# A change to a kernel

A Trainium2 kernel in raw Bass. Each change is traced through the code before it is run; then its result is given, and at the end why.

## The inputs

From the reference program:

~~~python
kernel_name = 'mk_decoder_postln_d2_seqx_r4_aec3b8'
~~~

The reference program's inputs, by name, type and shape:

~~~text
x: float32 [32, 128, 256]
ctx_1024: float32 [32, 128, 256]
mask_BxS2_bk0: bool [32, 128]
L0_attn_a_param: float32 [256]
L0_attn_w_in: float32 [8, 32, 32]
L0_attn_b_in: float32 [8, 32]
L0_attn_w_a: float32 [8, 32, 32]
L0_attn_b_a: float32 [8, 32]
L0_xattn_Wq: float32 [256, 256]
L0_xattn_Wk: float32 [256, 256]
L0_xattn_Wv: float32 [256, 256]
L0_ffn_wg: float32 [256, 8]
L0_ffn_w1: float32 [8, 256, 1024]
L0_ffn_b1: float32 [8, 1024]
L0_ffn_w2: float32 [8, 1024, 256]
L0_ffn_b2: float32 [8, 256]
L1_attn_wq: float32 [256, 2, 128]
L1_attn_wk: float32 [256, 2, 128]
L1_attn_wv: float32 [256, 2, 128]
L1_attn_wo: float32 [2, 128, 256]
L1_xattn_Wq: float32 [256, 256]
L1_xattn_bq: float32 [256]
L1_xattn_Wk: float32 [256, 256]
L1_xattn_bk: float32 [256]
L1_xattn_Wv: float32 [256, 256]
L1_xattn_bv: float32 [256]
L1_xattn_Wo: float32 [256, 256]
L1_xattn_bo: float32 [256]
L1_ffn_hasher_w: float32 [32, 256]
L1_ffn_keys: float32 [64, 32]
L1_ffn_values_down: float32 [64, 256, 32]
L1_ffn_values_up: float32 [64, 32, 256]
L1_ffn_scale: float32 [1]
~~~

## The kernel

This version passes the check below. Parts that the changes do not touch are left out, as marked.

~~~python
from contextlib import ExitStack
import numpy as np
import concourse.bass as bass
from concourse import mybir
F32 = mybir.dt.float32
BF16 = mybir.dt.bfloat16
F32R = mybir.dt.float32r
I32 = mybir.dt.int32
U8 = mybir.dt.uint8
ALU = mybir.AluOpType
ACT = mybir.ActivationFunctionType
AX = mybir.AxisListType.X
P = 128
B, S, D = 32, 128, 256
NC_ = D // P
UB = 2
T = UB * S
UNITS = B // UB
# ... lines 19 to 25 left out
GAMMA, THETA, SCALE_BASE = 0.96875, 10000.0, 512.0
# ... lines 27 to 29 left out
def constants():
# ... lines 31 to 34 left out
    scale = (scale_vec[None, :] ** (pos / f(SCALE_BASE))[:, None]).astype(f)
# ... lines 36 to 104 left out
class Unit:
    def __init__(self, i, c, m=2):
        self.i, self.c, self.m = i, c, m
        self.fixed = isinstance(i, int)
    @property
    def n(self):
        return self.c if self.fixed else self.i * self.m + self.c
    def div(self, k):
        return self.c // k if self.fixed else self.i * (self.m // k) + self.c // k
    @property
    def p(self):
        return self.c % 2
    def back(self, k):
        return Unit(self.i, self.c - k, self.m)
    def at(self, k, count):
        u = self.back(k)
        return u if not u.fixed or 0 <= u.n < count else None
# ... lines 122 to 131 left out
def done(eng, sem, u, per=1):
    if u.fixed and u.n < 0:
        return
    eng.wait_ge(sem, (u.n + 1) * per)
def landed(eng, sems, u, per=1):
    if u.fixed and u.n < 0:
        return
    eng.wait_ge(sems[u.p], (u.div(2) + 1) * (16 * per))
# ... lines 140 to 143 left out
def decoder(nc, a, where, out):
    ctx = ExitStack()
    with ctx:
# ... lines 147 to 155 left out
        def bank(k):
            return psum[:, k, :]
# ... lines 158 to 173 left out
        def table(name):
            at, n = where[name]
            return const[:, at:at + n]
# ... lines 177 to 181 left out
        w.update({n: sb(n, [P, NC_, D]) for n in ("L1_xattn_Wq", "L1_xattn_Wo")})
# ... lines 183 to 185 left out
        VEC_ROWS = 10 + E0 * HID0 // P
        vec_rows = sb("vec_rows", [VEC_ROWS, P])
        vec = sb("vec", [P, VEC_ROWS])
        V_A, V_BIN, V_BQ, V_BK, V_B1 = 0, 2, 6, 8, 10
# ... lines 190 to 193 left out
        kb_par = sb("kb_par", [P, 2, NC_])
        bv2_b = sb("bv2_b", [P, UB * D])
        bo_b = sb("bo_b", [P, D])
# ... lines 197 to 199 left out
        arena_x = Arena(nc, -(-nc.sbuf_base // 32) * 32, sb("arena_x", [P, ARENA_X]), ARENA_X)
# ... lines 201 to 203 left out
        mask_key = sb("mask_key", [P, B])
# ... lines 205 to 301 left out
        def setup_scalar(act):
# ... lines 303 to 306 left out
            nc.scalar.activation(sp_tmp[:, 0, :], vec[:, V_A:V_A + 2], ACT.Abs).then_inc(s_act_setup, 1)
            act.wait_ge(s_act_setup, 1)
            nc.scalar.activation(sp_tmp[:, 1, :], sp_tmp[:, 0, :], ACT.Exp, scale=-1.0).then_inc(s_act_setup, 1)
            act.wait_ge(s_act_setup, 2)
            nc.scalar.activation(sp_tmp[:, 2, :], sp_tmp[:, 1, :], ACT.Ln, bias=1.0).then_inc(s_act_setup, 1)
# ... lines 312 to 317 left out
        def setup_vector(dve):
# ... lines 319 to 321 left out
            nc.vector.tensor_copy(vec[:, :], bank(7)[:, 0:VEC_ROWS]).then_inc(s_vec, 1)
            dve.wait_ge(s_vec, 1)
            nc.vector.tensor_scalar(hgate_b[:, :], vec[:, V_BIN:V_BIN + 4], 0.5, None, ALU.mult).then_inc(s_setup, 1)
# ... lines 325 to 327 left out
            nc.vector.tensor_copy(mask_key[:, :], bank(6)[:, 0:B]).then_inc(s_mask, 1)
# ... lines 329 to 337 left out
        def setup_tables(dve):
            dve.wait_ge(s_tables, 16)
            nc.vector.tensor_scalar(kb_par[:, 0, :], vec[:, V_BK:V_BK + 2], table("even_heads"), None,
                                    ALU.mult).then_inc(s_setup, 1)
            nc.vector.tensor_scalar(kb_par[:, 1, :], vec[:, V_BK:V_BK + 2], table("odd_heads"), None,
                                    ALU.mult).then_inc(s_setup, 1)
            nc.vector.tensor_copy(causal_bf[:, :], table("causal")).then_inc(s_setup, 1)
# ... lines 345 to 380 left out
        def to_feature(dst, src):
            for c in range(NC_):
                for b in range(UB):
                    ins = nc.tensor.transpose(dst[:, c * T + b * S:c * T + (b + 1) * S],
                                              src[:, b, c * P:(c + 1) * P], ident)
            return ins
        def project_features(dst, name, src):
            for m in range(NC_):
                for c in range(NC_):
                    ins = nc.tensor.matmul(dst[:, m * T:(m + 1) * T], w[name][:, c, m * P:(m + 1) * P],
                                           src[:, c, :], start=(c == 0), stop=(c == NC_ - 1))
            return ins
# ... lines 393 to 398 left out
        def chunks(ap):
            return ap.rearrange("p (c t) -> p c t", c=NC_)
# ... lines 401 to 414 left out
        def carry(pool, k):
            nc.gpsimd.tensor_tensor(pool_cell[:, k:k + 1], pool_cell[:, 7:8], pool_cell[:, 7:8], ALU.add)
# ... lines 417 to 473 left out
        def a_tensor(pe):
# ... lines 475 to 483 left out
            def step(t):
# ... lines 485 to 515 left out
                if u4:
# ... lines 517 to 520 left out
                    project(bank(5), "L0_xattn_Wk", A["cF"][:, u4.p], par=True).then_inc(a_k, 1)
# ... lines 522 to 528 left out
                if u4:
                    done(pe, a_x1F, u4)
                    done(pe, a_qp, u4.back(1), 2)
                    project(bank(4), "L0_xattn_Wq", A["x1F"][:, u4.p], par=True).then_inc(a_q, 1)
                if u6:
                    done(pe, a_x2, u6)
                    done(pe, a_x2F, u6.back(1))
                    to_feature(bank(0), A["x2"][:, u6.p]).then_inc(aT_x2, 1)
                if u3:
                    done(pe, a_x1, u3)
                    to_feature(bank(1), A["x1"][:, u3.p]).then_inc(aT_x1, 1)
# ... lines 540 to 557 left out
                if u3:
# ... lines 559 to 561 left out
                    to_feature(bank(3), A["cx"][:, u3.p]).then_inc(aT_c, 1)
                if u0:
                    landed(pe, a_in, u0)
                    done(pe, a_thx, u0.back(1))
                    to_feature(bank(2), A["x"][:, u0.p]).then_inc(aT_x, 1)
# ... lines 567 to 572 left out
        def a_scalar(act):
            act.wait_ge(s_setup, N_DECAY)
            act.wait_ge(a_init, 2)
            def step(t):
                u0, u1, u2, u3, u4, u6 = (t.at(k, UNITS) for k in (0, 1, 2, 3, 4, 6))
                if u2:
                    done(act, a_min, u2)
                    done(act, a_mg, u2.back(2))
                    nc.scalar.activation(A["m"][:, u2.p], A["a"][:, u2.p], ACT.Square, scale=0.5).then_inc(a_sq, 1)
                    done(act, a_sq, u2)
                    nc.scalar.activation(A["m"][:, u2.p], A["m"][:, u2.p], ACT.Sqrt, bias=0.25,
                                         scale=-1.0).then_inc(a_rt, 1)
                if u1:
                    done(act, a_gate, u1)
                    for c in range(NC_):
                        ins = nc.scalar.activation(A["tha"][:, u1.p, c, :], bank(3)[:, c * T:(c + 1) * T], ACT.Tanh,
                                                   bias=hgate_b[:, 2 + c:3 + c], scale=0.5)
                    ins.then_inc(a_tha, 1)
                    done(act, a_g1, u1.back(2))
                    for c in range(NC_):
                        ins = nc.scalar.activation(A["thx"][:, u1.p, c, :], bank(2)[:, c * T:(c + 1) * T], ACT.Tanh,
                                                   bias=hgate_b[:, c:c + 1], scale=0.5)
# ... lines 595 to 598 left out
                    for c in range(NC_):
                        ins = nc.scalar.activation(A["a"][:, u1.p, c, :], A["tha"][:, u1.p, c, :], ACT.Exp,
                                                   bias=ndecay[:, c:c + 1], scale=ndecay[:, c:c + 1])
                    ins.then_inc(a_dec, 1)
                    done(act, a_u, u1.back(2))
                    for c in range(NC_):
                        ins = nc.scalar.activation(seq(A["inv"][:, u1.p, c, :])[:, :, 1:S],
                                                   seq(A["tha"][:, u1.p, c, :])[:, :, 0:S - 1], ACT.Exp,
                                                   bias=pdecay[:, c:c + 1], scale=pdecay[:, c:c + 1])
                    ins.then_inc(a_inv, 1)
                if u6:
                    done(act, aT_x2, u6)
                    done(act, a_logit, u6.back(2))
                    nc.scalar.activation(A["x2F"][:, u6.p], chunks(bank(0)), ACT.Copy).then_inc(a_x2F, 1)
                if u3:
                    done(act, aT_x1, u3)
                    done(act, a_q, u3.back(2))
                    nc.scalar.activation(A["x1F"][:, u3.p], chunks(bank(1)), ACT.Copy).then_inc(a_x1F, 1)
                if u6:
                    done(act, a_logit, u6)
                    nc.scalar.activation(logits[:, bass.ds(u6.n * UB, UB), :],
                                         bank(7)[:, 256:256 + UB * E0].rearrange("p (b e) -> p b e", e=E0),
                                         ACT.Copy).then_inc(a_lg, 1)
                if u4:
                    done(act, a_v, u4)
                    done(act, a_ret, u4.back(2))
                    nc.scalar.activation(A["v"][:, u4.p], seqs(bank(6)), ACT.Copy).then_inc(a_vs, 1)
                if u3:
# ... lines 627 to 629 left out
                    nc.scalar.activation(A["cF"][:, u3.p], chunks(bank(3)), ACT.Copy).then_inc(a_cF, 1)
                if u0:
                    done(act, aT_x, u0)
                    done(act, a_r1, u0.back(2))
                    nc.scalar.activation(A["xF"][:, u0.p], chunks(bank(2)), ACT.Copy).then_inc(a_xF, 1)
# ... lines 635 to 851 left out
        def r_ranks(pe):
            pe.wait_ge(r_v, RV_ONEHOT)
            oh = R["oh"].rearrange("p c b e -> p (c b e)")
            nc.tensor.matmul(bank(0), table("before"), oh, start=True, stop=True)
            nc.tensor.matmul(bank(1), table("ones"), oh, start=True, stop=True).then_inc(r_rank, 1)
# ... lines 857 to 866 left out
        KV_FIRST = 9
# ... lines 868 to 870 left out
        def kv_project(pe, u):
            landed4(pe, kv_in, u)
            done(pe, kv_s, u.back(2), 2)
            project_features(bank(2 + 2 * u.p), "L1_xattn_Wk", KV["cF"][:, u.c % 4])
            project_rows(bank(3 + 2 * u.p), "L1_xattn_Wv", KV["cF"][:, u.c % 4]).then_inc(kv_p, 1)
        def kv_tensor(pe):
# ... lines 877 to 879 left out
            for n in range(1, KV_FIRST):
                kv_project(pe, Unit(0, n, 4))
# ... lines 882 to 890 left out
        def kv_scalar(act):
            def step(u):
                done(act, kv_p, u)
                landed4(act, kv_st, u.back(4))
                nc.scalar.activation(KV["kv"][:, u.c % 4, 0], bank(2 + 2 * u.p), ACT.Copy).then_inc(kv_s, 1)
                nc.scalar.activation(KV["kv"][:, u.c % 4, 1], bank(3 + 2 * u.p), ACT.Copy).then_inc(kv_s, 1)
            for n in range(KV_FIRST):
                step(Unit(0, n, 4))
        def r_sync(sp):
# ... lines 900 to 903 left out
            def step(t):
# ... lines 905 to 907 left out
                if u2:
                    done(sp, kv_s, u2, 2)
                    sp.dma_start(kv_d[u2.n], KV["kv"][:, u2.c % 4]).then_inc(kv_st[u2.c % 4], 16)
            for n in range(KV_FIRST + 2):
                step(Unit(0, n, 4))
# ... lines 913 to 949 left out
        def m_gpsimd(pool):
# ... lines 951 to 953 left out
            for n in range(TILES):
                u = Unit(0, n)
                done(pool, m_T, u.back(2))
                for q in range(MS):
                    at = n * MS + q
                    nc.gpsimd.indirect_dma_start(
                        out=M["x"][:, u.p, q, :], out_offset=None, in_=x2_d.rearrange("b s d -> (b s) d"),
                        in_offset=bass.IndirectOffsetOnAxis(ap=slot_row[:, at:at + 1], axis=0),
# ... lines 962 to 973 left out
        def m_tensor(pe):
            pe.wait_ge(kv_s, 2 * KV_FIRST)
            def step(t):
# ... lines 977 to 996 left out
                if u0:
                    landed(pe, m_in, u0, MS)
# ... lines 999 to 1014 left out
        def m_scalar(act):
            def step(t):
                u = t.at(1, TILES)
                if u:
                    if u.c % 2 == 0:
                        act.wait_ge(m_b1, u.div(2) + 1)
                    for m in range(HC):
# ... lines 1022 to 1026 left out
                        nc.scalar.activation(M["hr"][:, m % 4, :], bank(2 + m % 4), ACT.Relu,
                                             bias=b1_e[:, (u.c // 2) % 2, m:m + 1]).then_inc(m_hs, 1)
                        if m == 0:
                            done(act, m_yp, u.back(1))
                        nc.scalar.activation(M["h"][:, 0, m, :], bank(2 + m % 4), ACT.Relu,
                                             bias=b1_e[:, (u.c // 2) % 2, m:m + 1]).then_inc(m_hh, 1)
                u0 = t.at(0, TILES)
                if u0:
                    done(act, m_T, u0)
                    done(act, m_hp, u0.back(2), HC)
                    for c in range(NC_):
                        nc.scalar.activation(M["xF"][:, u0.p, 0, c, :], bank(c), ACT.Copy).then_inc(m_xh, 1)
# ... lines 1039 to 1051 left out
        def m_vector(dve):
            def step(t):
                u = t.at(1, TILES)
                if u:
                    v = u.back(-2)
                    more = not (v.fixed and v.n >= TILES)
                    if u.c % 2 == 0:
                        done(dve, m_hs, u.back(3), HC)
                        nc.vector.tensor_scalar(b1_e[:, (u.c // 2) % 2, :],
                                                vec[:, bass.ds(u.div(2) * HC + V_B1, HC)], 0.0, None,
# ... lines 1062 to 1077 left out
                if u:
                    done(dve, m_yp, u)
                    landed(dve, m_st, u.back(2))
                    for k in range(2):
                        nc.vector.tensor_tensor(M["y"][:, u.p, 2 * k:2 * k + 2, :], seqs(bank(6 + k)),
                                                b2_b[:, bass.ds(u.div(2), 1), :].broadcast_to([P, 2, D]),
                                                ALU.add).then_inc(m_y, 1)
            for k in range(M_BEFORE, 2 * PIECES):
                split_piece(dve, Unit(0, 0), k // PIECES, k % PIECES)
# ... lines 1087 to 1098 left out
        C = {}
        for n in ("x2", "v", "x4"):
# ... lines 1101 to 1130 left out
        KV_REST = UNITS - KV_FIRST
        arena_x.reset(9216)
        KV["cF_rest"] = arena_x.take([P, KV_REST, NC_, T])
        arena_x.reset(13312)
        KV["kv_rest"] = arena_x.take([P, 4, 2, NC_ * T])
        kr_in, kr_st = [sem(f"kr_in_{k}") for k in range(KV_REST)], [sem(f"kr_st_{k}") for k in range(4)]
# ... lines 1137 to 1140 left out
        def kv_rest_tensor(pe):
            for k in range(KV_REST):
                pe.wait_ge(kr_in[k], 16)
                done(pe, kr_s, Unit(0, k - 2), 2)
                project_features(bank(4 + 2 * (k % 2)), "L1_xattn_Wk", KV["cF_rest"][:, k])
                project_rows(bank(5 + 2 * (k % 2)), "L1_xattn_Wv", KV["cF_rest"][:, k]).then_inc(kr_p, 1)
            pe.wait_ge(kr_s, 2 * KV_REST)
        def kv_rest_scalar(act):
            for k in range(KV_REST):
                act.wait_ge(kr_p, k + 1)
                landed4(act, kr_st, Unit(0, k - 4, 4))
                for j in range(2):
                    nc.scalar.activation(KV["kv_rest"][:, k % 4, j], bank(4 + 2 * (k % 2) + j),
                                         ACT.Copy).then_inc(kr_s, 1)
                act.wait_ge(kr_s, 2 * (k + 1))
                act.dma_start(kv_d[KV_FIRST + k], KV["kv_rest"][:, k % 4]).then_inc(kr_st[k % 4], 16)
        def c_sync(sp):
            def step(t):
                if t.fixed and t.n < 2:
                    for k in ((0, 1), range(2, KV_REST))[t.n]:
# ... lines 1161 to 1166 left out
                if u:
                    done(sp, c_x4, u)
                    sp.dma_start(x4_u[u.n], C["x4"][:, u.p]).then_inc(c_st[u.p], 16)
                if t.fixed and t.n == 0:
                    sp.dma_start(X["mask_u8"], a["mask"].rearrange("(a b) s -> a (b s)", a=1)
                                 .broadcast_to([P, B * S])).then_inc(x_mask_in, 16)
                if t.fixed and t.n == UNITS:
                    for k in range(4):
                        sp.wait_ge(kr_st[k], 16 * ((KV_REST + 3 - k) // 4))
                    for k in range(E_EARLY):
                        e_load(sp, Unit(0, k, 4))
# ... lines 1178 to 1190 left out
        def ln_result(act, u, src, dst, stats, sems):
            done(act, sems[2], u, 2)
            for b in range(UB):
                ins = nc.scalar.activation(dst[:, b, :], src[:, b, :], ACT.Identity, scale=stats[:, b, 8:9],
                                           bias=stats[:, b, 11:12])
            ins.then_inc(sems[3], 1)
        def c_gpsimd(pool):
# ... lines 1198 to 1200 left out
            def step(t):
# ... lines 1202 to 1204 left out
                if u:
                    landed(pool, c_y, u.back(2), 4)
                    nc.gpsimd.tensor_copy(c_idx_t[:, u.p], slot_g[:, :, bass.ds(u.n * UB, UB)]).then_inc(c_idx, 1)
                    done(pool, c_idx, u)
                    carry(pool, 2)
                    done(pool, c_mix, u.back(2), 2)
                    carry(pool, 3)
                    for k in range(TOP0):
                        for b in range(UB):
                            nc.gpsimd.indirect_dma_start(
                                out=C["y"][:, u.p, k, b, :], out_offset=None, in_=y_d,
                                in_offset=bass.IndirectOffsetOnAxis(ap=c_idx_t[:, u.p, k, b:b + 1], axis=0),
                                ).then_inc(c_y[u.p], 16)
                if u0:
                    root_and_shift(pool, u0, C_st3, ln3)
# ... lines 1220 to 1225 stand in the diff
        def c_tensor(pe):
            kv_rest_tensor(pe)
            def project(u, k, name, s_out, read):
                for r in read:
# ... lines 1230 to 1235 left out
            def step(t):
                u1, u2, u3 = (t.at(k, UNITS) for k in (2, 3, 4))
                if u1:
                    done(pe, c_x3, u1)
                    done(pe, c_x3F, u1.back(1))
                    to_feature(bank(0), C["x3"][:, u1.c % 4]).then_inc(c_x3T, 1)
# ... lines 1242 to 1250 left out
                if u2:
# ... lines 1252 to 1259 left out
                    for b in range(UB):
                        for h in range(H1):
                            n = b * H1 + h
                            ins = nc.tensor.matmul(bank(4)[:, n * S:(n + 1) * S],
                                                   C["q"][:, u2.p, h, b * S:(b + 1) * S],
# ... lines 1265 to 1270 stand in the diff
                    done(pe, c_pTs, u3)
                    done(pe, c_vs, u3)
                    done(pe, c_os, u3.back(1))
                    for b in range(UB):
# ... lines 1275 to 1286 left out
                if u3:
                    done(pe, c_r4, u3.back(1))
                    done(pe, c_os, u3)
                    for b in range(UB):
                        for h in range(H1):
# ... lines 1292 to 1297 stand in the diff
            def step(t):
                u0, u1, u2, u3, u4 = (t.at(k, UNITS) for k in (1, 2, 3, 4, 5))
                if u1:
                    done(act, c_x3T, u1)
                    done(act, c_v, u1.back(1))
                    nc.scalar.activation(C["x3F"], chunks(bank(0)), ACT.Copy).then_inc(c_x3F, 1)
                if u3:
                    done(act, c_pT, u3)
                    done(act, c_o, u3.back(1))
                    nc.scalar.activation(C["pT"], heads(bank(5)), ACT.Copy).then_inc(c_pTs, 1)
                if u4:
                    landed(act, c_st, u4.back(2))
                    ln_result(act, u4, C["r4"], C["x4"][:, u4.p], C_st4, ln4)
                if u1:
                    done(act, c_q, u1)
                    done(act, c_S, u1.back(2))
                    nc.scalar.activation(C["q"][64:P, u1.p], bank(1)[64:P, :].rearrange("p (h t) -> p h t", h=H1),
                                         ACT.Copy).then_inc(c_q2, 1)
                if u3:
                    done(act, c_o, u3)
                    done(act, c_wo, u3.back(1))
                    nc.scalar.activation(C["oF"], chunks(bank(6)), ACT.Copy).then_inc(c_os, 1)
                if u2:
                    done(act, c_sub, u2)
                    done(act, c_pT, u2.back(2))
                    done(act, c_sum, u2.back(2))
                    for n in range(UB * H1):
                        ins = nc.scalar.activation(C["e"][:, u2.p, n, :], heads(bank(4))[:, n, :], ACT.Exp,
# ... lines 1326 to 1331 stand in the diff
                    nc.scalar.activation(C["k"][64:P], bank(2)[64:P, :].rearrange("p (h t) -> p h t", h=H1),
                                         ACT.Copy).then_inc(c_k2, 1)
                if u0:
                    done(act, c_r4, u0.back(4))
                    ln_result(act, u0, C["r"], C["x3"][:, u0.c % 4], C_st3, ln3)
                if u2:
                    done(act, c_sum, u2)
                    for n in range(UB * H1):
                        ins = nc.scalar.activation(C["e"][:, u2.p, n, :], C["e"][:, u2.p, n, :], ACT.Copy,
                                                   scale=C["rec"][:, n:n + 1])
                    ins.then_inc(c_p, 1)
                if u1:
# ... lines 1344 to 1349 stand in the diff
                s3 = heads(src)
                d3, t3 = heads(dst.rearrange("p h t -> p (h t)")), heads(t2.rearrange("p h t -> p (h t)"))
                def tb(name, lo, hi):
                    return table(name)[lo:hi, None, :].broadcast_to([hi - lo, UB * H1, S])
                nc.vector.tensor_tensor(d3[0:64], s3[0:64], tb("rope_cos", 0, 64), ALU.mult)
                nc.vector.tensor_tensor(t3[0:32], s3[32:64], tb("rope_sin", 32, 64), ALU.mult)
                nc.vector.tensor_tensor(t3[32:64], s3[0:32], tb("rope_sin", 0, 32), ALU.mult).then_inc(s_t, 1)
            def mix(u, k):
                for b in range(UB):
                    ins = nc.vector.scalar_tensor_tensor(
                        C["r"][:, b, :], C["y"][:, u.p, k, b, :], gates[:, k, bass.ds(u.n * UB + b, 1)],
                        C["x2"][:, u.p, b, :] if k == 0 else C["r"][:, b, :], ALU.mult, ALU.add)
                ins.then_inc(c_mix, 1)
            def step(t):
# ... lines 1364 to 1372 left out
                if u0:
                    landed(dve, c_in, u0)
                    landed(dve, c_y, u0, 4)
# ... lines 1376 to 1396 left out
                    done(dve, c_S, u1.back(1))
                    done(dve, c_kr, u1.back(1))
                    rope_products(bank(2), C["k"], C["t2k"], c_kt)
                if u2:
# ... lines 1401 to 1406 stand in the diff
        add("tensor", c_tensor)
        add("scalar", c_scalar)
        add("vector", c_vector)
        arena_x.reset()
        VW = 2 * HD
        X = {}
        X["x4"] = arena_x.take([P, 2, UB, D])
        X["kv"] = arena_x.take([P, 2, 2, NC_ * T])
        X["x4F"] = arena_x.take([P, NC_, T])
        X["mask_u8"] = arena_x.take([P, B * S // 4]).bitcast(U8)
        X["q"] = arena_x.take([P, 2, NC_, T])
        X["k"] = arena_x.take([P, 2, 2, NC_ * T])
        X["mask"] = arena_x.take([P, T]).bitcast(BF16).rearrange("p (u t) -> p u t", u=2)
        X["mask_key"] = arena_x.take([P, 2, UB])
# ... lines 1421 to 1423 left out
        X["xb"] = arena_x.take([P, 4, UB, D])
# ... lines 1425 to 1431 left out
        x_mask_in, x_mask, x_mkey = sem("x_mask_in"), sem("x_mask"), sem("x_mkey")
        X_st = sb("X_st", [P, UB, 10])
        x_in, x_st = sem2("x_in"), sem2("x_st")
        x_xT, x_q, x_S, x_mxT, x_less, x_pv, x_wo = (
            sem("x_" + n) for n in ("xT", "q", "S", "mxT", "less", "pv", "wo"))
        x_xF, x_qs, x_ks, x_ex, x_mT = (
            sem("x_" + n) for n in ("xF", "qs", "ks", "ex", "mT"))
        x_vs, x_mx, x_rec, x_at, x_r, x_xb, x_one = (
            sem("x_" + n) for n in ("vs", "mx", "rec", "at", "r", "xb", "one"))
# ... lines 1441 to 1443 left out
        def seq_done(eng, s, u, b, per=1, k=None):
            if u.fixed and u.n < 0:
                return
            if b < 0:
                u, b = u.back(1), b + 2
                if u.fixed and u.n < 0:
                    return
            eng.wait_ge(s, u.n * (2 * per) + (b * per + (per if k is None else k)))
        E_EARLY = 2
        def e_load(sp, u):
            done(sp, x_xb, u.back(2))
            done(sp, x_xT, u.back(2))
            landed(sp, c_st, u)
            sp.dma_start(X["x4"][:, u.p], x4_u[u.n]).then_inc(x_in[u.p], 16)
            done(sp, x_ks, u.back(2), 4)
            done(sp, x_vs, u.back(2))
            sp.dma_start(X["kv"][:, u.p], kv_d[u.n]).then_inc(x_in[u.p], 16)
# ... lines 1461 to 1463 left out
        def e_sync(sp):
            def step(t):
# ... lines 1466 to 1475 left out
                if t.fixed and t.n == UNITS - 1:
                    d_load(sp, Unit(0, 0, 4))
                    d_load(sp, Unit(0, 1, 4))
            pipelined(sp, UNITS, E_LAG, step, unroll=4, peel=4, tail=E_TAIL)
            e_store(sp, Unit(0, UNITS - 2, 4))
# ... lines 1481 to 1486 stand in the diff
                if u:
# ... lines 1488 to 1512 stand in the diff
        D0, D1 = Unit(0, 0, 4), Unit(0, 1, 4)
        def e_tensor(pe):
            for part in (c_os, c_ex, c_pTs):
                pe.wait_ge(part, UNITS)
            pe.wait_ge(x_one, 6)
            def scores(u, b):
                seq_done(pe, x_mT, u, b - 1)
                for quad in range(4):
                    row = slice(32 * quad, 32 * quad + 1)
                    nc.tensor.matmul(bank(quad), mask_one[row, :],
                                     X["mask"][row, u.p, None, b * S:(b + 1) * S].broadcast_to([1, 4, S]),
# ... lines 1524 to 1531 left out
                ins.then_inc(x_S, 1)
            def turn_max(u, b):
                seq_done(pe, x_mx, u, b)
                nc.tensor.transpose(bank(0)[:, 0:P], X["mx"][:, b, :], ident).then_inc(x_mxT, 1)
            def keys_first(u, b, half):
                seq_done(pe, x_mT, u, b)
                seq_done(pe, x_ex, u, b, 2, 1) if half else seq_done(pe, x_ex, u, b - 1, 2)
# ... lines 1539 to 1543 left out
                for j in range(4):
                    c, par = divmod(j, 2)
                    for quad in (2 * half, 2 * half + 1):
                        rows = slice(32 * quad, 32 * quad + 32)
                        ins = nc.tensor.matmul(bank(4 + quad % 2)[:, j * S:(j + 1) * S],
                                               X["k"][rows, u.p, par, c * T + b * S:c * T + (b + 1) * S],
                                               X["q"][rows, u.p, c, b * S:(b + 1) * S],
                                               start=False, stop=(j == 3), skip_group_check=True)
                ins.then_inc(x_less, 1)
            def values(u, b):
                seq_done(pe, x_ex, u, b, 2)
                seq_done(pe, x_at, u, b - 1)
                for c in range(NC_):
                    for par in range(2):
                        for kind in range(2):
                            for quad in range(4):
                                at = (4 * quad + 2 * c + par) * S
                                left = (X["v"][:, u.p, b, 8 * c + 2 * quad + par, :], X["half"][:, par, :])[kind]
                                ins = nc.tensor.matmul(
                                    bank(7)[32 * quad:32 * quad + 32, (kind * NC_ + c) * S:(kind * NC_ + c + 1) * S],
                                    left, X["eT"][:, b, at:at + S],
                                    start=(c == par == kind == 0), stop=(c == par == kind == 1), skip_group_check=True)
                ins.then_inc(x_pv, 1)
            def step(t):
# ... lines 1568 to 1571 left out
                if u1:
                    done(pe, x_qs, u1)
                    done(pe, x_ks, u1, 4)
                    done(pe, x_mask, u1)
                    scores(u1, 0)
                if u3:
                    if u1:
                        done(pe, x_qs, u1)
# ... lines 1580 to 1582 left out
                if u2:
                    keys_first(u2, 1, 0)
                    if not u1:
                        seq_done(pe, x_mx, u2, 1)
# ... lines 1587 to 1591 left out
                if u2 and not u1:
                    seq_done(pe, x_mT, u2, 1)
                    d_turn(pe, D1, 0)
                if u2:
                    keys_first(u2, 1, 1)
                if u2 and not u1:
# ... lines 1598 to 1608 stand in the diff
                    d_turn(pe, D0, 6)
                if u1:
                    keys_first(u1, 0, 0)
                if u2:
                    values(u2, 1)
                if u2 and not u1:
                    d_weights_turn(pe, D0)
# ... lines 1616 to 1624 stand in the diff
                    keys_first(u1, 0, 1)
            pipelined(pe, UNITS, E_LAG, step, unroll=4, peel=4, tail=E_TAIL)
        def e_scalar(act):
            def exps(u, b, half):
                seq_done(act, x_less, u, b, 2, half + 1)
                seq_done(act, x_pv, u.back(1), b)
                nc.scalar.activation(X["eT"][:, b, half * 1024:(half + 1) * 1024].rearrange("p (q n) -> p q n", q=2),
                                     psum[:, 4:6, :], ACT.Exp, scale=HD ** -0.5,
                                     bias=X["mask_key"][:, u.p, b:b + 1]).then_inc(x_ex, 1)
            def less_rows(u, b):
                seq_done(act, x_mxT, u, b)
                seq_done(act, x_less, u.back(1), b, 2)
                nc.scalar.activation(X["mT"][:, b, :], bank(0)[:, 0:P], ACT.Copy).then_inc(x_mT, 1)
            def step(t):
                u0, u1, u2 = t.at(0, UNITS), t.at(1, UNITS), t.at(2, UNITS)
                if u1:
                    done(act, x_mkey, u1)
# ... lines 1642 to 1648 left out
                    exps(u2, 1, 1)
                if u2 and not u1:
                    d_take_turned(act, D1, 0)
                    d_exp(act, D0)
                    d_high_x5(act, D0)
# ... lines 1654 to 1671 stand in the diff
                    exps(u1, 0, 0)
# ... lines 1673 to 1684 stand in the diff
        def e_residual(dve, u):
            done(dve, x_wo, u)
            done(dve, x_xb, u)
            done(dve, x_x5, u.back(1))
            nc.vector.tensor_tensor(X["r"], seqs(bank(6)), X["xb"][:, u.c % 4], ALU.add).then_inc(x_r, 1)
            done(dve, x_r, u)
            ln_stats(dve, u, X["r"], X_st, ln5)
# ... lines 1692 to 1698 stand in the diff
            for par in range(2):
# ... lines 1700 to 1705 stand in the diff
                seq_done(dve, x_mxT, u.back(1), b)
                nc.vector.tensor_reduce(X["mx"][:, b, :].rearrange("p (q j) -> p q j", q=4)[:, :, 0:4],
                                        psum[:, 0:4, :].rearrange("p q (k s) -> p q k s", s=S), AX, ALU.max,
                                        negate=True).then_inc(x_mx, 1)
            def normalise(u, b):
                seq_done(dve, x_pv, u, b)
                seq_done(dve, x_at, u, b - 1)
                nc.vector.reciprocal(X["rec"], bank(7)[:, D:2 * D].rearrange("p (c s) -> p c s", c=NC_))\
                    .then_inc(x_rec, 1)
                seq_done(dve, x_rec, u, b)
# ... lines 1716 to 1718 left out
            def step(t):
# ... lines 1720 to 1740 left out
                if u0:
                    landed(dve, x_in, u0, 2)
                    seq_done(dve, x_pv, u0.back(2), 1)
                    for par in range(2):
                        ins = nc.vector.tensor_tensor(
                            X["v"][:, u0.p].rearrange("p b (i k) o -> p (b i) k o", k=2)[:, :, par,
                                                                                       par * HD:(par + 1) * HD],
                            X["kv"][:, u0.p, 1].rearrange("p (i k d) -> p i k d", k=2, d=HD)[:, :, par, :],
                            bv2_b[:, :].rearrange("p (i k d) -> p i k d", k=2, d=HD)[:, :, par, :], ALU.add)
# ... lines 1750 to 1765 left out
        add("vector", e_vector)
# ... lines 1767 to 1814 left out
        def slice_done(eng, s, u, k):
            if k < 0:
                u, k = u.back(1), k + SL
            seq_done(eng, s, u, k // 4, 4, k % 4 + 1)
# ... lines 1819 to 1833 left out
        def d_load(sp, u):
            landed(sp, d_st, u.back(4))
            landed(sp, x_st, u)
# ... lines 1837 to 1851 left out
        def d_sync(sp):
            def step(t):
# ... lines 1854 to 1856 left out
                if t.fixed and t.n == 2:
                    e_store(sp, Unit(0, UNITS - 1, 4))
# ... lines 1859 to 1866 left out
        def d_gpsimd(pool):
            def step(t):
                u2, u3 = t.at(2, UNITS), t.at(3, UNITS)
                for s in range(SL):
# ... lines 1871 to 1875 left out
                    if s == 1 and t.fixed and t.n == 2:
                        rstd(pool, Unit(0, UNITS - 1, 4), X_st, ln5)
# ... lines 1878 to 1880 left out
        def d_turn(pe, u, k):
            landed(pe, d_in, u)
            done(pe, d_xF, u.back(1))
            to_feature(bank(k), K["x5"][:, u.c % 4]).then_inc(d_xT, 1)
# ... lines 1885 to 1908 left out
        def d_tensor(pe):
# ... lines 1910 to 1912 left out
            def up(u, s):
                slice_done(pe, d_gl, u, s)
                if u.fixed and u.n == 0 and s == 0:
                    pe.wait_ge(x_r, UNITS)
                if u.fixed and u.n == 1 and s == 0:
                    seq_done(pe, x_at, Unit(0, UNITS - 1), 1)
# ... lines 1919 to 1926 left out
            def step(t):
                u0, u1, u2, u3 = (t.at(k, UNITS) for k in range(4))
                for s in range(SL):
                    if u2:
# ... lines 1931 to 1933 left out
                        if u2.fixed and u2.n == 0 and s == 2:
                            seq_done(pe, x_ex, Unit(0, UNITS - 1), 1, 2)
# ... lines 1936 to 1949 left out
                    if s == 1 and t.fixed and t.n == 2:
                        e_output(pe, Unit(0, UNITS - 1, 4))
# ... lines 1952 to 1960 left out
        def d_take_turned(act, u, k):
# ... lines 1962 to 1964 left out
            nc.scalar.activation(K["x5F"][:, u.p], chunks(bank(k)), ACT.Copy).then_inc(d_xF, 1)
        def d_take_hash(act, u, k):
            done(act, d_h, u)
            done(act, d_sim, u.back(1))
            nc.scalar.activation(K["hF"], bank(k)[0:PD, 0:T], ACT.Copy).then_inc(d_hF, 1)
        def d_take_similar(act, u):
            done(act, d_sim, u)
            done(act, d_top, u.back(1), N_TOP)
            nc.scalar.activation(K["sim"], bank(1)[:, T:T + UB * NE1].rearrange("p (b e) -> p b e", b=UB),
                                 ACT.Copy).then_inc(d_sims, 1)
# ... lines 1975 to 1977 left out
        def d_high_x5(act, u):
            done(act, d_xF, u)
            slice_done(act, d_z, u.back(2), SL - 1)
            nc.scalar.activation(K["x5P"][:, u.p, 0], K["x5F"][:, u.p], ACT.Copy).then_inc(d_xh, 1)
        def d_take_weights(act, u):
            done(act, d_wTp, u)
            done(act, d_wst, u.back(1), 32)
            nc.scalar.activation(K["wT"], bank(1)[:, T + S:T + 2 * S], ACT.Copy).then_inc(d_wT, 1)
        def d_scalar(act):
            def high(u, s):
                slice_done(act, d_g, u, s)
                slice_done(act, d_up, u, s - 4)
                nc.scalar.activation(K["gP"][:, s % 4, 0], K["g"][:, s % 2], ACT.Copy).then_inc(d_gh, 1)
            def step(t):
                u0, u1, u2 = t.at(0, UNITS), t.at(1, UNITS), t.at(2, UNITS)
                for s in range(SL):
                    if u2:
                        slice_done(act, d_z, u2, s)
                        slice_done(act, d_t, u2, s - 2)
                        nc.scalar.activation(K["th"][:, s % 2], bank(2 + s % 4).rearrange("p (k t) -> p k t", k=2),
                                             ACT.Tanh,
                                             scale=0.5).then_inc(d_th, 1)
# ... lines 2000 to 2110 left out
def kernel(**inputs):
# ... lines 2112 to 2114 left out
    table, where = constants()
# ... lines 2116 to 2130 left out
~~~

## The check

Each version is built for the chip and then run in the instruction-level simulator with its race detector on. The run must end, and the outputs must be finite and agree with the reference within bounds. A version can fail by a data race, a semaphore race, a deadlock, NaN or inf, wrong values, a read of memory that it has not written, or a refusal by the build. The simulator fills memory that was never written with NaN and refuses most reads of bytes that still belong to an earlier tile. The race detector takes semaphore waits and drains, with what follows from them, as order. Queue order serves between TensorE's matmuls and transposes, except in the row-tile case below; on another engine it does not order a compute instruction's write after an earlier compute instruction's read, whatever the distance. It also counts as data races, when nothing orders them, two engines on one PSUM bank and 32-partition quadrant, reads included; two matmuls from different row tiles of one tiling mode into one bank and quadrant; and two Pool instructions in which different Q7 cores both read or both write the same 16 partitions, the cores being counted from each operand's start partition. A wait on an engine's compute instruction covers its earlier compute instructions. Most reads of SBUF or PSUM bytes last written under another tensor's name are refused, padding included.

## Change 1, to the kernel above

~~~diff
--- before.py
+++ after.py
@@ -1220,6 +1220,8 @@
                 if u1:
                     rope_sum(u1, C["q"][:, u1.p], C["t2q"], c_qt, c_qr)
                     rope_sum(u1, C["k"], C["t2k"], c_kt, c_kr)
+                if t.fixed and t.n == UNITS + 3:
+                    e_prepare(pool, Unit(0, 0, 4))
             pipelined(pool, UNITS, C_LAG, step, unroll=4)
         def heads(ap):
             return ap.rearrange("p (n s) -> p n s", s=S)
@@ -1265,6 +1267,8 @@
                                                    C["k"][:, h, b * S:(b + 1) * S], start=False,
                                                    stop=(n == UB * H1 - 1), skip_group_check=True)
                     ins.then_inc(c_S, 1)
+                if t.fixed and t.n == UNITS + 2:
+                    e_turn(pe, Unit(0, 0, 4), 0)
                 if u1:
                     project(u1, 2, "L1_attn_wk", c_k, (c_kt, c_k2))
                 if u3:
@@ -1292,6 +1296,8 @@
                             ins = nc.tensor.matmul(bank(7)[:, b * D:(b + 1) * D], C["oF"][:, h, b * S:(b + 1) * S],
                                                    w["L1_attn_wo"][:, h, :], start=(h == 0), stop=(h == H1 - 1))
                     ins.then_inc(c_wo, 1)
+                if t.fixed and t.n == UNITS + 2:
+                    e_query(pe, Unit(0, 0, 4), 1)
             pipelined(pe, UNITS, C_LAG, step, unroll=4)
         def c_scalar(act):
             kv_rest_scalar(act)
@@ -1326,6 +1332,8 @@
                                                    scale=1.0 / P, bias=C["less"][:, n:n + 1],
                                                    accum_out=C["sum"][:, u2.p, n:n + 1])
                     ins.then_inc(c_ex, 1)
+                if t.fixed and t.n == UNITS + 2:
+                    e_take_turned(act, Unit(0, 0, 4), 0)
                 if u1:
                     done(act, c_k, u1)
                     done(act, c_S, u1.back(1))
@@ -1344,6 +1352,10 @@
                     done(act, c_v, u1)
                     done(act, c_o, u1.back(2))
                     nc.scalar.activation(C["v"][:, u1.p], seqs(bank(3)), ACT.Copy).then_inc(c_vs, 1)
+                if t.fixed and t.n == UNITS + 2:
+                    e_take_query(act, Unit(0, 0, 4), 1)
+                if t.fixed and t.n == UNITS + 3:
+                    e_keys(act, Unit(0, 0, 4))
             pipelined(act, UNITS, C_LAG, step, unroll=4)
         def c_vector(dve):
             def rope_products(src, dst, t2, s_t):
@@ -1401,6 +1413,10 @@
                     done(dve, c_ex, u2)
                     done(dve, c_p, u2.back(1))
                     nc.vector.reciprocal(C["rec"], C["sum"][:, u2.p]).then_inc(c_sum, 1)
+                if t.fixed and t.n == UNITS + 2:
+                    for k in range(4):
+                        dve.wait_ge(kr_st[k], 16 * ((KV_REST + 3 - k) // 4))
+                    e_constants(dve)
             pipelined(dve, UNITS, C_LAG, step, unroll=4)
         add("sync", c_sync)
         add("gpsimd", c_gpsimd)
@@ -1481,6 +1497,25 @@
             for part, per in ((x_ks, 4), (x_vs, 1), (x_q, 1), (x_mask, 1), (x_xb, 1)):
                 sp.wait_ge(part, UNITS * per)
             d_spread(sp, Unit(0, 0, 4), None)
+        def e_prepare(pool, u):
+            landed(pool, x_in, u, 2)
+            done(pool, x_r, u.back(4))
+            for b in range(UB):
+                ins = nc.gpsimd.tensor_tensor(X["xb"][:, u.c % 4, b, :], X["x4"][:, u.p, b, :], bo_b[:, :],
+                                              ALU.add)
+            ins.then_inc(x_xb, 1)
+            if u.fixed and u.n == 0:
+                pool.wait_ge(x_mask_in, 16)
+            seq_done(pool, x_S, u.back(2), 1)
+            done(pool, x_mkey, u.back(1))
+            carry(pool, 4)
+            nc.gpsimd.tensor_copy(X["mask"][:, u.p, :],
+                                  X["mask_u8"][:, bass.ds(u.n * T, T)]).then_inc(x_mask, 1)
+            seq_done(pool, x_ex, u.back(2), 1, 2)
+            done(pool, x_mask, u)
+            carry(pool, 5)
+            nc.gpsimd.tensor_copy(X["mask_key"][:, u.p, :],
+                                  mask_key[:, bass.ds(u.n * UB, UB)]).then_inc(x_mkey, 1)
         def e_gpsimd(pool):
             def step(t):
                 u = t.at(3, UNITS)
@@ -1488,25 +1523,34 @@
                     rstd(pool, u, X_st, ln5)
                 u = t.at(0, UNITS)
                 if u:
-                    landed(pool, x_in, u, 2)
-                    done(pool, x_r, u.back(4))
-                    for b in range(UB):
-                        ins = nc.gpsimd.tensor_tensor(X["xb"][:, u.c % 4, b, :], X["x4"][:, u.p, b, :], bo_b[:, :],
-                                                      ALU.add)
-                    ins.then_inc(x_xb, 1)
-                    if t.fixed and t.n == 0:
-                        pool.wait_ge(x_mask_in, 16)
-                    seq_done(pool, x_S, u.back(2), 1)
-                    done(pool, x_mkey, u.back(1))
-                    carry(pool, 4)
-                    nc.gpsimd.tensor_copy(X["mask"][:, u.p, :],
-                                          X["mask_u8"][:, bass.ds(u.n * T, T)]).then_inc(x_mask, 1)
-                    seq_done(pool, x_ex, u.back(2), 1, 2)
-                    done(pool, x_mask, u)
-                    carry(pool, 5)
-                    nc.gpsimd.tensor_copy(X["mask_key"][:, u.p, :],
-                                          mask_key[:, bass.ds(u.n * UB, UB)]).then_inc(x_mkey, 1)
+                    if not (u.fixed and u.n == 0):
+                        e_prepare(pool, u)
             pipelined(pool, UNITS, E_LAG, step, unroll=4, peel=4, tail=E_TAIL)
+        def e_turn(pe, u, k):
+            landed(pe, x_in, u, 2)
+            to_feature(bank(k), X["x4"][:, u.p]).then_inc(x_xT, 1)
+        def e_query(pe, u, k):
+            done(pe, x_xF, u)
+            project_features(bank(k), "L1_xattn_Wq", X["x4F"]).then_inc(x_q, 1)
+        def e_take_turned(act, u, k):
+            done(act, x_xT, u)
+            done(act, x_q, u.back(1))
+            nc.scalar.activation(X["x4F"], chunks(bank(k)), ACT.Copy).then_inc(x_xF, 1)
+        def e_take_query(act, u, k):
+            done(act, x_q, u)
+            for c in range(NC_):
+                ins = nc.scalar.activation(X["q"][:, u.p, c, :], bank(k)[:, c * T:(c + 1) * T],
+                                           ACT.Identity, bias=vec[:, V_BQ + c:V_BQ + c + 1])
+            ins.then_inc(x_qs, 1)
+        def e_keys(act, u):
+            landed(act, x_in, u, 2)
+            seq_done(act, x_less, u.back(2), 1, 2)
+            for par, name in enumerate(("even_heads", "odd_heads")):
+                for c in range(NC_):
+                    nc.scalar.activation(X["k"][:, u.p, par, c * T:(c + 1) * T],
+                                         X["kv"][:, u.p, 0, c * T:(c + 1) * T], ACT.Identity,
+                                         bias=kb_par[:, par, c:c + 1],
+                                         scale=table(name)).then_inc(x_ks, 1)
         def e_output(pe, u):
             seq_done(pe, x_at, u, 1)
             project_rows(bank(6), "L1_xattn_Wo", X["aF"]).then_inc(x_wo, 1)
@@ -1598,11 +1642,10 @@
                     d_hash(pe, D1, 1)
                 if u1:
                     scores(u1, 1)
-                if u0:
-                    landed(pe, x_in, u0, 2)
+                if u0 and not (u0.fixed and u0.n == 0):
                     done(pe, x_r, u0.back(3))
                     done(pe, x_qs, u0.back(1))
-                    to_feature(bank(6), X["x4"][:, u0.p]).then_inc(x_xT, 1)
+                    e_turn(pe, u0, 6)
                 if u1 and not u0:
                     done(pe, x_r, u3)
                     done(pe, x_qs, u1)
@@ -1616,9 +1659,8 @@
                     d_similar(pe, D1)
                 if u1:
                     turn_max(u1, 1)
-                if u0:
-                    done(pe, x_xF, u0)
-                    project_features(bank(6), "L1_xattn_Wq", X["x4F"]).then_inc(x_q, 1)
+                if u0 and not (u0.fixed and u0.n == 0):
+                    e_query(pe, u0, 6)
                 if u1 and not u0:
                     d_hash(pe, D0, 6)
                 if u1:
@@ -1654,18 +1696,9 @@
                     d_take_hash(act, D1, 1)
                     d_take_weights(act, D0)
                     d_take_similar(act, D1)
-                if u0:
-                    landed(act, x_in, u0, 2)
-                    seq_done(act, x_less, u0.back(2), 1, 2)
-                    for par, name in enumerate(("even_heads", "odd_heads")):
-                        for c in range(NC_):
-                            nc.scalar.activation(X["k"][:, u0.p, par, c * T:(c + 1) * T],
-                                                 X["kv"][:, u0.p, 0, c * T:(c + 1) * T], ACT.Identity,
-                                                 bias=kb_par[:, par, c:c + 1],
-                                                 scale=table(name)).then_inc(x_ks, 1)
-                    done(act, x_xT, u0)
-                    done(act, x_q, u0.back(1))
-                    nc.scalar.activation(X["x4F"], chunks(bank(6)), ACT.Copy).then_inc(x_xF, 1)
+                if u0 and not (u0.fixed and u0.n == 0):
+                    e_keys(act, u0)
+                    e_take_turned(act, u0, 6)
                 if u1 and not u0:
                     d_take_turned(act, D0, 6)
                 if u1:
@@ -1673,12 +1706,8 @@
                     less_rows(u1, 1)
                 if u1 and not u0:
                     d_take_hash(act, D0, 6)
-                if u0:
-                    done(act, x_q, u0)
-                    for c in range(NC_):
-                        ins = nc.scalar.activation(X["q"][:, u0.p, c, :], bank(6)[:, c * T:(c + 1) * T], ACT.Identity,
-                                                   bias=vec[:, V_BQ + c:V_BQ + c + 1])
-                    ins.then_inc(x_qs, 1)
+                if u0 and not (u0.fixed and u0.n == 0):
+                    e_take_query(act, u0, 6)
                 if u1:
                     exps(u1, 0, 1)
             pipelined(act, UNITS, E_LAG, step, unroll=4, peel=4, tail=E_TAIL)
@@ -1692,7 +1721,7 @@
         def e_result(dve, u):
             landed(dve, x_st, u.back(2))
             ln_apply(dve, u, X["r"], X["x5"][:, u.p], X_st, ln5)
-        def e_vector(dve):
+        def e_constants(dve):
             nc.vector.memset(X["v"].rearrange("p a b h o -> p (a b h o)"), 0.0).then_inc(x_one, 1)
             nc.vector.memset(X["half"].rearrange("p a o -> p (a o)"), 0.0).then_inc(x_one, 1)
             dve.wait_ge(x_one, 2)
@@ -1700,6 +1729,7 @@
                 nc.vector.memset(X["half"][:, par, par * HD:(par + 1) * HD], 1.0).then_inc(x_one, 1)
             nc.vector.memset(X["mx"].rearrange("p b o -> p (b o)"), 0.0).then_inc(x_one, 1)
             nc.vector.tensor_copy(X["pick"], table("pick")[:, :, None].broadcast_to([P, 4, P])).then_inc(x_one, 1)
+        def e_vector(dve):
             dve.wait_ge(x_one, 6)
             def less_max(u, b):
                 seq_done(dve, x_S, u, b)
~~~

### Trace

1. Hunks in order.
 - c_gpsimd: at t = UNITS+3, `e_prepare(pool, Unit(0, 0, 4))`. It writes X["xb"], X["mask"], X["mask_key"] and increments x_xb, x_mask, x_mkey.
 - c_tensor: at t = UNITS+2, `e_turn(pe, ..., 0)` into bank 0 (x_xT), and at the step's end `e_query(pe, ..., 1)` into bank 1 (x_q).
 - c_scalar: at UNITS+2, `e_take_turned` (bank 0 to X["x4F"], x_xF) and `e_take_query` (bank 1 to X["q"], x_qs); at UNITS+3, `e_keys` (X["k"], x_ks).
 - c_vector: at UNITS+2, waits on kr_st, then `e_constants` (X["v"], "half", "mx", "pick", x_one).
 - New helpers carry the old bodies. The E steps skip unit 0 in e_gpsimd, e_tensor and e_scalar. e_vector keeps `dve.wait_ge(x_one, 6)`.

2. Do the guarded steps run, and once each? UNITS = 32/2 = 16, so t = 18 and 19. c_scalar has `t.at(k, UNITS) for k in (1, 2, 3, 4, 5)`, so its last unit 15 needs t = 20. `at` returns None only for a fixed t, so every t from 16 up must be fixed. Steps 18 and 19 therefore exist on each queue. In E, t = 0 is fixed, so `u0.fixed and u0.n == 0` excludes exactly unit 0. Counts of x_xb, x_xT, x_q, x_qs, x_ks (4 per unit) and x_one (2+2+1+1 = 6) are unchanged.

3. Names: e_prepare, e_turn and X are defined after c_gpsimd is passed to `add`. The untouched c_sync already calls `e_load` and reads `X["mask_u8"]`, both defined later, so the bodies run after the scope is filled. No name error follows.

4. Is the data there? c_sync at t = 16 waits for all kr_st and runs `e_load` for units 0 and 1. Unit 0 needs c_st[0] at 16, then increments x_in[0] by 16 twice. `landed(…, x_in, u, 2)` for unit 0 waits for (0+1)*32 = 32, so both loads have landed. Unit 2 shares x_in[0], but its x4 load waits x_xb and x_xT of unit 0, both produced behind that 32; the ACT wait in e_keys cannot be met early by unit 2. mask_u8 was loaded at t = 0 and is guarded by x_mask_in at 16.

5. Bank 0 at t = 18. On PE, u1 = at(2) is None, u2 = 15, u3 = 14. The last C transpose into bank 0 was unit 15 at t = 17; ACT reads it in `C["x3F"], chunks(bank(0))`, incrementing c_x3F. Does PE know of that read? The unit 15 q, k and v projections need x3F; their exact wait is left out. The printed ACT order gives another chain: the scores of unit 15 read C["q"][64:P], copied by ACT in c_q2 after c_x3F. The scores precede e_turn. Their own waits are in left-out lines, but they must cover that operand. Bank 0 is free on that basis.

6. Bank 1. Readers for unit 15 are ACT (c_q2, t = 17) and the vector rope products (c_qt). e_query waits x_xF, an ACT instruction of t = 18, which covers c_q2. The vector reads feed `rope_sum(u1, C["q"]…, c_qt, c_qr)` on Pool, whose result the unit 15 scores read earlier in the same PE step. Both readers are finished before the query matmul.

7. Next writers of banks 0 and 1 are `scores(0, 0)` in E. They wait x_qs, x_ks at 4 and x_mask; x_qs is the ACT read of bank 1, and it follows x_xF, the read of bank 0, on the same engine. Ordered.

8. Deadlock at t = 18. PE e_turn waits only on DMA issued by SP at t = 16. ACT before e_take_turned needs, among others, c_pT(14), c_o(14), c_wo(13), c_sub(15) and, for ln_result(13), Pool's part of the ln4 statistics of unit 13. PE e_query then needs x_xF, whose ACT predecessors are all ahead of e_query. e_take_query needs x_q and, before it, c_sum(15) from the vector step, which is issued before e_constants. The kr_st waits were met by ACT's own stores at the start of c_scalar. No cycle.

9. Space for e_constants. In words, x4 ends at 1024, kv 3072, x4F 3584, mask_u8 4608, q 5632, k 7680, mask 7936, mask_key 7940. The later tensors can cross cF_rest (9216 to 12800) and kv_rest (13312 to 17408). KV_REST = 16-9 = 7; the waits are 16 times 2, 2, 2, 1, matching stores k = 0,4 / 1,5 / 2,6 / 3. A finished store implies kr_s, which implies kr_p, the PE read of cF_rest. So the memsets follow every user. Pool's write of xb follows x_in, which SP issued after the same kr_st waits. Whether any C tensor shares these words is in left-out lines.

10. What did the old x_one order carry? e_tensor waits x_one at 6; formerly that came after all of c_vector, so it covered c_r4(15), the vector read of bank 7. Now x_one is reached at t = 18, before c_r4(15). Does `values(0, 0)` then overwrite bank 7 unordered? It waits x_ex. x_ex(0,0) needs x_less, which needs x_mT, then x_mxT, then x_mx, a vector reduction issued after c_vector ended; x_mx covers c_r4(15). In addition ACT's ln_result(15) waits on statistics computed from r4. The lost order is replaced.

11. Other banks after the weaker x_one. Bank 6 for unit 1's `e_turn(pe, u0, 6)`: its last C reader is c_os on ACT, waited at UNITS. Bank 5: c_pTs waited. Bank 4: c_ex waited, and the vector read behind c_sub precedes c_ex. Bank 2: c_kt feeds the unit 15 scores. Bank 3: c_vs precedes c_os(15) on ACT. Nothing is left open.

12. Unit 1 in E: x4F is overwritten after `done(act, x_q, u.back(1))`, the early query of unit 0. The x_qs wait of `u0.back(1)` remains before e_turn. In e_keys, X["k"] slot 0 is fresh for unit 0 and reads kv after 32. ACT doing e_take_turned before e_keys changes no dependency.

13. Engine rules: Pool touches only SBUF; PSUM is read by ACT; the transposes write fp32 PSUM as before. Pool's carry calls keep their places between the same waits. The wait for the Wq weights lies in left-out lines; e_tensor's printed head held none, so it is not among the moved lines.

14. Weighing: no fault was met. The riskiest moved order is x_one against the bank 7 read of c_r4(15), closed by `seq_done(pe, x_mx, u, b)` in turn_max ahead of the chain to x_ex. The residue is hidden aliasing of C with the early-written X tensors. The forecast is that the version passes.

Verdict before the run: it passes the check (chance of passing: 82 in 100).

### Result

The version passed the check. It also gave the right result on a Trainium2 chip.

## Why change 1 passed

A near version failed with a data race:

~~~text
RaceCondition: Single-core race (core 0)
WRITE(arena_x) without proper synchronization with prior op WRITE(arena_x) which is DVE instruction #903, but this WRITE is only synchronized with DVE instructions through #902. The current op is SDMA packets on HWDGE queue of SP (qSPDynamicHW) engines 0,1,2,3,4,5,6,7,8,9,10,11,12,13,14,15 (#150 on engine 0).
Prior Instruction I-15809 : DVE Memset out=[dt.float32@arena_x_set+11016:[[23040, 128], [1, 2048]]] mode=Const constant=0  update:S[x_one]++1
[cut]
~~~

From that version to this one:

~~~diff
--- before.py
+++ after.py
@@ -1359,5 +1359,4 @@
             pipelined(act, UNITS, C_LAG, step, unroll=4)
         def c_vector(dve):
-            e_constants(dve)
             def rope_products(src, dst, t2, s_t):
                 s3 = heads(src)
@@ -1415,4 +1414,8 @@
                     done(dve, c_p, u2.back(1))
                     nc.vector.reciprocal(C["rec"], C["sum"][:, u2.p]).then_inc(c_sum, 1)
+                if t.fixed and t.n == UNITS + 2:
+                    for k in range(4):
+                        dve.wait_ge(kr_st[k], 16 * ((KV_REST + 3 - k) // 4))
+                    e_constants(dve)
             pipelined(dve, UNITS, C_LAG, step, unroll=4)
         add("sync", c_sync)
~~~

It holds because of where `e_constants(dve)` runs and what it waits for. Its first memset covers X["v"]. The near version's message places that write at arena words 11016 to 13064 (2048 words). `KV["cF_rest"]` starts at 9216 and takes 7·2·256 = 3584 words, ending at 12800, so the two overlap in 11016 to 12800, inside loads k = 3 to 6.

The near version called `e_constants(dve)` at the head of `c_vector`, with no wait on those loads. Its message pairs DVE memset #903 with a DMA write on SP's queue that is synchronised only through #902. That DMA is likely one of the `cF_rest` loads, since the early `e_load` targets end at word 3072.

This version first runs `dve.wait_ge(kr_st[k], 16 * ((KV_REST + 3 - k) // 4))`, which asks for 32, 32, 32 and 16. A landed store follows `kr_s`, which follows `kr_p`, PE's read of the slice, which follows `kr_in`. All seven loads and reads therefore precede the memset.

The rule comes from the message and the check: two engines' writes to the same bytes need a semaphore chain. The DMA page agrees that a full count means the data landed. In the starting kernel the memsets stood in `e_vector`, queued on DVE after all of `c_vector`.

The trace in hindsight. The forecast was right. Step 9 decided it: it found that later X tensors could cross `cF_rest`, and followed the `kr_st` waits back to PE's read. Its sums recount correctly (9216 to 12800, 13312 to 17408, stores 2, 2, 2, 1). It did not have the address of X["v"], which the message gives as 11016.



Steps 5, 6, 9 and 13 leaned on left-out lines: PE's waits before the unit 15 projections and scores, whether C tensors share the early-written X words, and the wait for the Wq weights. The simulator pass settles those for its own rules: no race or unwritten read appeared. The chip's right result is separate evidence for that run.

To carry over. When initialising memsets move into an earlier phase that shares an arena, compute which older tensors their words cover, and check that the writing engine waits on a semaphore chain ending after the last load and read there.
